# Mamba scan: the tensor engine's group sums over the states, issued in two column halves behind successive units

A Trainium2 kernel in raw Bass, reviewed for correctness before it was run.

## The reference

~~~python
import numpy as np
import jax
import jax.numpy as jnp
def _softmax(x, axis=-1):
    return jax.nn.softmax(x, axis=axis)
def _gelu(x):
    return jax.nn.gelu(x, approximate=True)
def _silu(x):
    return jax.nn.silu(x)
def _sigmoid(x):
    return jax.nn.sigmoid(x)
def _layernorm(x, axis=-1, eps=1e-05):
    m = jnp.mean(x, axis=axis, keepdims=True)
    v = jnp.var(x, axis=axis, keepdims=True)
    return (x - m) / jnp.sqrt(v + eps)
def _scatter_add(tgt, idx, src, axis=0):
    return tgt.at[idx].add(src)
def _segment_sum(src, seg, n):
    return jax.ops.segment_sum(src, seg, n)
kernel_name = 'mk_macaron_d2_jaxref_r4_6ea76e'
def setup_inputs(seed: int=0):
    np.random.seed(seed)
    _w = jnp.asarray
    def _L0_attn_setup():
        import jax, jax.numpy as jnp
        import numpy as np
        D_MODEL = 256
        N_HEADS = 16
        key = jax.random.key(seed)
        k1, k2, k3, k4 = jax.random.split(key, 4)
        B, T, D = (4, 512, D_MODEL)
        x = jax.random.normal(k1, (B, T, D), dtype=jnp.float32)
        w_qkv = jax.random.normal(k2, (D, 3 * D), dtype=jnp.float32) / np.sqrt(D)
        w_out = jax.random.normal(k3, (D, D), dtype=jnp.float32) / np.sqrt(D)
        b_out = jax.random.normal(k4, (D,), dtype=jnp.float32) * 0.01
        return {'x': x, 'w_qkv': w_qkv, 'w_out': w_out, 'b_out': b_out}
    _L0_attn_in = _L0_attn_setup()
    def _L0_ffn_setup():
        import jax, jax.numpy as jnp
        import numpy as np
        B, S, H = (4, 512, 256)
        E = 8
        GS = 2
        NG = E // GS
        F = int(H * 4 * (2.0 / 3.0))
        key = jax.random.key(seed)
        ks = jax.random.split(key, 7)
        sc_h = 1.0 / np.sqrt(H)
        sc_f = 1.0 / np.sqrt(F)
        return {'x': jax.random.normal(ks[0], (B, S, H), dtype=jnp.float32), 'Wr': jax.random.normal(ks[1], (H, E), dtype=jnp.float32) * sc_h, 'br': jnp.zeros((E,), dtype=jnp.float32), 'W_up': jax.random.normal(ks[2], (NG, H, F), dtype=jnp.float32) * sc_h, 'b_up': jax.random.normal(ks[3], (NG, F), dtype=jnp.float32) * 0.01, 'W_down': jax.random.normal(ks[4], (E, F, H), dtype=jnp.float32) * sc_f, 'b_down': jax.random.normal(ks[5], (E, H), dtype=jnp.float32) * 0.01}
    _L0_ffn_in = _L0_ffn_setup()
    def _L1_attn_setup():
        import jax, jax.numpy as jnp
        import numpy as np
        D_MODEL = 256
        D_INNER = 512
        D_STATE = 16
        D_CONV = 4
        DT_RANK = 64
        B_SZ = 2
        L_SEQ = 512
        EPS = 1e-06
        def _silu(v):
            return v * jax.nn.sigmoid(v)
        key = jax.random.key(seed)
        ks = jax.random.split(key, 9)
        def g(k, shape, scale=0.02):
            return jax.random.normal(k, shape, jnp.float32) * scale
        return {'x': jax.random.normal(ks[0], (B_SZ, L_SEQ, D_MODEL), jnp.float32), 'ln_gamma': jnp.ones((D_MODEL,), jnp.float32), 'ln_beta': jnp.zeros((D_MODEL,), jnp.float32), 'in_proj_w': g(ks[1], (2 * D_INNER, D_MODEL)), 'conv_w': g(ks[2], (D_INNER, 1, D_CONV), 0.1), 'conv_b': g(ks[3], (D_INNER,), 0.1), 'x_proj_w': g(ks[4], (DT_RANK + 2 * D_STATE, D_INNER)), 'dt_proj_w': g(ks[5], (D_INNER, DT_RANK), 0.1), 'dt_proj_b': g(ks[6], (D_INNER,), 0.1), 'A_log': jnp.log(jnp.broadcast_to(jnp.arange(1, D_STATE + 1, dtype=jnp.float32), (D_INNER, D_STATE))), 'D': jnp.ones((D_INNER,), jnp.float32), 'out_proj_w': g(ks[7], (D_MODEL, D_INNER))}
    _L1_attn_in = _L1_attn_setup()
    def _L1_ffn_setup():
        import jax, jax.numpy as jnp
        import numpy as np
        DIM = 256
        def _reference_tuple_inner(x, W_r, W_k, W_v, mu_r, mu_k):
            B, T, C = x.shape
            x_prev = jnp.concatenate([jnp.zeros((B, 1, C), x.dtype), x[:, :-1, :]], axis=1)
            xr = mu_r * x + (1.0 - mu_r) * x_prev
            xk = mu_k * x + (1.0 - mu_k) * x_prev
            r = jax.nn.sigmoid(jnp.einsum('btc,dc->btd', xr, W_r))
            k = jnp.einsum('btc,dc->btd', xk, W_k)
            k_act = jnp.square(jax.nn.relu(k))
            out = r * jnp.einsum('btc,dc->btd', k_act, W_v)
            new_state = x[:, -1, :]
            return (out, new_state)
        key = jax.random.key(seed)
        ks = jax.random.split(key, 6)
        B, T, C = (8, 512, DIM)
        x = jax.random.normal(ks[0], (B, T, C), dtype=jnp.float32)
        s = 1.0 / np.sqrt(C)
        W_r = jax.random.uniform(ks[1], (C, C), jnp.float32, -s, s)
        W_k = jax.random.uniform(ks[2], (C, C), jnp.float32, -s, s)
        W_v = jax.random.uniform(ks[3], (C, C), jnp.float32, -s, s)
        mu_r = jax.random.uniform(ks[4], (C,), jnp.float32)
        mu_k = jax.random.uniform(ks[5], (C,), jnp.float32)
        return {'x': x, 'W_r': W_r, 'W_k': W_k, 'W_v': W_v, 'mu_r': mu_r, 'mu_k': mu_k}
    _L1_ffn_in = _L1_ffn_setup()
    _d = {'L0_attn_x': _L0_attn_in['x'], 'L0_attn_w_qkv': _L0_attn_in['w_qkv'], 'L0_attn_w_out': _L0_attn_in['w_out'], 'L0_attn_b_out': _L0_attn_in['b_out'], 'L0_ffn_Wr': _L0_ffn_in['Wr'], 'L0_ffn_br': _L0_ffn_in['br'], 'L0_ffn_W_up': _L0_ffn_in['W_up'], 'L0_ffn_b_up': _L0_ffn_in['b_up'], 'L0_ffn_W_down': _L0_ffn_in['W_down'], 'L0_ffn_b_down': _L0_ffn_in['b_down'], 'L1_attn_ln_gamma': _L1_attn_in['ln_gamma'], 'L1_attn_ln_beta': _L1_attn_in['ln_beta'], 'L1_attn_in_proj_w': _L1_attn_in['in_proj_w'], 'L1_attn_conv_w': _L1_attn_in['conv_w'], 'L1_attn_conv_b': _L1_attn_in['conv_b'], 'L1_attn_x_proj_w': _L1_attn_in['x_proj_w'], 'L1_attn_dt_proj_w': _L1_attn_in['dt_proj_w'], 'L1_attn_dt_proj_b': _L1_attn_in['dt_proj_b'], 'L1_attn_A_log': _L1_attn_in['A_log'], 'L1_attn_D': _L1_attn_in['D'], 'L1_attn_out_proj_w': _L1_attn_in['out_proj_w'], 'L1_ffn_W_r': _L1_ffn_in['W_r'], 'L1_ffn_W_k': _L1_ffn_in['W_k'], 'L1_ffn_W_v': _L1_ffn_in['W_v'], 'L1_ffn_mu_r': _L1_ffn_in['mu_r'], 'L1_ffn_mu_k': _L1_ffn_in['mu_k']}
    _x0 = _d['L0_attn_x']
    _d['L0_attn_x'] = jax.random.normal(jax.random.fold_in(jax.random.key(seed), 1), (8, 1024, 256), dtype=_x0.dtype)
    del _x0
    return _d
def reference(L0_attn_x, L0_attn_w_qkv, L0_attn_w_out, L0_attn_b_out, L0_ffn_Wr, L0_ffn_br, L0_ffn_W_up, L0_ffn_b_up, L0_ffn_W_down, L0_ffn_b_down, L1_attn_ln_gamma, L1_attn_ln_beta, L1_attn_in_proj_w, L1_attn_conv_w, L1_attn_conv_b, L1_attn_x_proj_w, L1_attn_dt_proj_w, L1_attn_dt_proj_b, L1_attn_A_log, L1_attn_D, L1_attn_out_proj_w, L1_ffn_W_r, L1_ffn_W_k, L1_ffn_W_v, L1_ffn_mu_r, L1_ffn_mu_k):
    def _L0_attn_ref(x, w_qkv, w_out, b_out):
        import jax, jax.numpy as jnp
        import numpy as np
        D_MODEL = 256
        N_HEADS = 16
        B, T, D = x.shape
        h = N_HEADS
        Hd = D // h
        qkv = jnp.einsum('btd,de->bte', x, w_qkv).reshape(B, T, 3, h, Hd)
        q = jnp.transpose(qkv[:, :, 0], (0, 2, 1, 3))
        k = jnp.transpose(qkv[:, :, 1], (0, 2, 1, 3))
        v = jnp.transpose(qkv[:, :, 2], (0, 2, 1, 3))
        scale = 1.0 / jnp.sqrt(jnp.array(Hd, dtype=x.dtype))
        logits = jnp.einsum('bhqd,bhkd->bhqk', q, k) * scale
        mask = jnp.tril(jnp.ones((T, T), dtype=x.dtype))
        big_neg = jnp.array(-10000000000.0, dtype=x.dtype)
        logits = logits + (1.0 - mask)[None, None, :, :] * big_neg
        attn = jax.nn.softmax(logits, axis=-1)
        out = jnp.einsum('bhqk,bhkd->bhqd', attn, v)
        out = jnp.transpose(out, (0, 2, 1, 3)).reshape(B, T, D)
        return jnp.einsum('btd,de->bte', out, w_out) + b_out
    def _L0_ffn_ref(x, Wr, br, W_up, b_up, W_down, b_down):
        import jax, jax.numpy as jnp
        import numpy as np
        B, S, H = (4, 512, 256)
        E = 8
        GS = 2
        NG = E // GS
        F = int(H * 4 * (2.0 / 3.0))
        b, s, h = x.shape
        n_tok = b * s
        k = n_tok // E
        xf = x.reshape(n_tok, h)
        logits = xf @ Wr + br
        Sm = jax.nn.softmax(logits, axis=-1)
        G_t, idx_t = jax.lax.top_k(Sm.T, k)
        G = G_t.T
        idx = idx_t.T
        tokens = xf[idx]
        group = jnp.arange(E) // GS
        Wu = W_up[group]
        bu = b_up[group]
        mid = jax.nn.silu(jnp.einsum('keh,ehf->kef', tokens, Wu) + bu)
        out = jnp.einsum('kef,efh->keh', mid, W_down) + b_down
        y = jnp.zeros_like(xf).at[idx].add(G[..., None] * out)
        return y.reshape(b, s, h)
    def _L1_attn_ref(x, ln_gamma, ln_beta, in_proj_w, conv_w, conv_b, x_proj_w, dt_proj_w, dt_proj_b, A_log, D, out_proj_w):
        import jax, jax.numpy as jnp
        import numpy as np
        D_MODEL = 256
        D_INNER = 512
        D_STATE = 16
        D_CONV = 4
        DT_RANK = 64
        B_SZ = 2
        L_SEQ = 512
        EPS = 1e-06
        def _silu(v):
            return v * jax.nn.sigmoid(v)
        B, L, _ = x.shape
        mu = x.mean(-1, keepdims=True)
        var = x.var(-1, keepdims=True)
        h = (x - mu) / jnp.sqrt(var + EPS) * ln_gamma + ln_beta
        xz = jnp.einsum('bld,ed->bel', h, in_proj_w)
        u, z = jnp.split(xz, 2, axis=1)
        up = jnp.pad(u, ((0, 0), (0, 0), (D_CONV - 1, 0)))
        uc = jax.lax.conv_general_dilated(up, conv_w, (1,), 'VALID', dimension_numbers=('NCH', 'OIH', 'NCH'), feature_group_count=D_INNER)
        uc = _silu(uc + conv_b[None, :, None])
        x_dbl = jnp.einsum('bdl,ed->ble', uc, x_proj_w)
        dt, Bm, Cm = jnp.split(x_dbl, [DT_RANK, DT_RANK + D_STATE], axis=-1)
        delta = jnp.einsum('blr,dr->bdl', dt, dt_proj_w) + dt_proj_b[None, :, None]
        delta = jax.nn.softplus(delta)
        A = -jnp.exp(A_log)
        deltaA = jnp.exp(jnp.einsum('bdl,dn->bdln', delta, A))
        Bm = jnp.transpose(Bm, (0, 2, 1))
        Cm = jnp.transpose(Cm, (0, 2, 1))
        deltaB_u = jnp.einsum('bdl,bnl,bdl->bdln', delta, Bm, uc)
        def step(state, inp):
            dA, dBu, Ct = inp
            state = dA * state + dBu
            y = jnp.einsum('bdn,bn->bd', state, Ct)
            return (state, y)
        init = jnp.zeros((B, D_INNER, D_STATE), jnp.float32)
        _, ys = jax.lax.scan(step, init, (jnp.moveaxis(deltaA, 2, 0), jnp.moveaxis(deltaB_u, 2, 0), jnp.moveaxis(Cm, 2, 0)))
        y = jnp.moveaxis(ys, 0, 2)
        y = y + uc * D[None, :, None]
        y = y * _silu(z)
        out = jnp.einsum('bdl,ed->ble', y, out_proj_w)
        return out + x
    def _L1_ffn_ref(x, W_r, W_k, W_v, mu_r, mu_k):
        import jax, jax.numpy as jnp
        import numpy as np
        DIM = 256
        def _reference_tuple_inner(x, W_r, W_k, W_v, mu_r, mu_k):
            B, T, C = x.shape
            x_prev = jnp.concatenate([jnp.zeros((B, 1, C), x.dtype), x[:, :-1, :]], axis=1)
            xr = mu_r * x + (1.0 - mu_r) * x_prev
            xk = mu_k * x + (1.0 - mu_k) * x_prev
            r = jax.nn.sigmoid(jnp.einsum('btc,dc->btd', xr, W_r))
            k = jnp.einsum('btc,dc->btd', xk, W_k)
            k_act = jnp.square(jax.nn.relu(k))
            out = r * jnp.einsum('btc,dc->btd', k_act, W_v)
            new_state = x[:, -1, :]
            return (out, new_state)
        return _reference_tuple_inner(x, W_r, W_k, W_v, mu_r, mu_k)[0]
    x = L0_attn_x
    x = x + 0.5 * _L0_ffn_ref(_layernorm(x, axis=-1), L0_ffn_Wr, L0_ffn_br, L0_ffn_W_up, L0_ffn_b_up, L0_ffn_W_down, L0_ffn_b_down)
    x = x + _L0_attn_ref(_layernorm(x, axis=-1), L0_attn_w_qkv, L0_attn_w_out, L0_attn_b_out)
    x = x + 0.5 * _L0_ffn_ref(_layernorm(x, axis=-1), L0_ffn_Wr, L0_ffn_br, L0_ffn_W_up, L0_ffn_b_up, L0_ffn_W_down, L0_ffn_b_down)
    x = x + 0.5 * _L1_ffn_ref(_layernorm(x, axis=-1), L1_ffn_W_r, L1_ffn_W_k, L1_ffn_W_v, L1_ffn_mu_r, L1_ffn_mu_k)
    x = x + _L1_attn_ref(_layernorm(x, axis=-1), L1_attn_ln_gamma, L1_attn_ln_beta, L1_attn_in_proj_w, L1_attn_conv_w, L1_attn_conv_b, L1_attn_x_proj_w, L1_attn_dt_proj_w, L1_attn_dt_proj_b, L1_attn_A_log, L1_attn_D, L1_attn_out_proj_w)
    x = x + 0.5 * _L1_ffn_ref(_layernorm(x, axis=-1), L1_ffn_W_r, L1_ffn_W_k, L1_ffn_W_v, L1_ffn_mu_r, L1_ffn_mu_k)
    return x
_drawn_inputs = setup_inputs
def setup_inputs(seed=0):
    import zlib
    import numpy as np
    out = dict(_drawn_inputs(seed))
    spreads = {'L0_ffn_br': (0.0, 0.1),
     'L1_attn_ln_gamma': (1.0, 0.2),
     'L1_attn_ln_beta': (0.0, 0.1),
     'L1_attn_D': (1.0, 0.2)}
    factors = {}
    for name, (base, spread) in spreads.items():
        noise = np.random.default_rng([zlib.crc32(name.encode()), seed]).standard_normal(out[name].shape)
        drawn = base * np.exp(spread * noise) if base else spread * noise
        out[name] = jnp.asarray(drawn.astype(out[name].dtype))
    for name, factor in factors.items():
        out[name] = (out[name] * factor).astype(out[name].dtype)
    return out
~~~

## The kernel before

This version passed the check below.

Parts that the change does not touch are left out, as marked.

~~~python
import concourse.bass as bass
from concourse import mybir
from contextlib import ExitStack
fp32 = mybir.dt.float32
bf16 = mybir.dt.bfloat16
fp16 = mybir.dt.float16
i32 = mybir.dt.int32
ACT = mybir.ActivationFunctionType
ALU = mybir.AluOpType
AX = mybir.AxisListType
P = 128
B, L, D = 8, 1024, 256
N_TOK = B * L
LT = L // P
DH = D // P
TILES = N_TOK // P
BANK = 512
EPS = 1e-5
E, GS, F = 8, 2, 682
CAP = N_TOK // E
NG = E // GS
FT = 6
FR = F - (FT - 1) * P
ROW = D + E
HI = 64
# ... lines 26 to 42 left out
class Pool_:
# ... lines 44 to 50 left out
    def sb(self, name, shape, dt=fp32):
        return self.ctx.enter_context(self.nc.sbuf_tensor(f"{self.stage}_{name}", shape, dt))
    def ps(self, name, shape, dt=fp32):
        return self.ctx.enter_context(self.nc.psum_tensor(f"{self.stage}_{name}", shape, dt))
    def sem(self, name):
        self.all_sems.append(self.nc.alloc_semaphore(f"{self.stage}_{name}"))
# ... lines 57 to 98 left out
def moe_router(nc, tag, x_in, x_out, xn_dram, Wr, br, consts, logit, fixed, front):
    with ExitStack() as ctx:
        a = Pool_(nc, ctx, tag)
        QC = 32
        NX, NO, NN, NPS = 5, 4, 3, 8
# ... lines 104 to 129 left out
        USES = [(b, "o", k) for b in range(2) for k in range(4)] if front else []
# ... lines 131 to 139 left out
        with nc.Block() as block:
# ... lines 141 to 286 left out
            def _(dve):
                def summed(b):
                    dve.wait_ge(xb_ready, b + 1)
                    for k in range(4):
# ... lines 291 to 293 left out
                def stat(b):
                    if front:
                        summed(b)
                        dve.wait_ge(y_ready, 4 * (b + 1))
                    else:
# ... lines 299 to 343 left out
def moe_choose(nc, tag, xn_dram, logit, slots, passing, inner, ident, same16, below16, pcol, trow):
    with ExitStack() as ctx:
# ... lines 346 to 349 left out
        S = a.sb("S", [P, E, TILES])
        Srow = a.sb("Srow", [P, TILES, E])
        SvT = a.sb("SvT", [P, 4, P])
        V = a.sb("V", [P, 512])
# ... lines 354 to 370 left out
        NH_, NLO = 64, CAP // 64
        H = a.sb("H", [P, NH_, 512], bf16)
        hot = a.sb("hot", [P, NLO, 512], bf16)
        LW = a.sb("LW", [P, NLO, 2, 512], bf16)
# ... lines 375 to 388 left out
        STEPS = 30
        with nc.Block() as block:
# ... lines 391 to 419 left out
            def _(pe):
# ... lines 421 to 434 left out
                pe.wait_ge(rows_ready, NLO // 4)
                for half in range(2):
                    pe.wait_ge(hot_ready, half + 1)
                    for g in range(2):
                        for k in range(TILES // 2):
                            s, t = 2 * half + k % 2, k // 2
                            for m in range(4):
                                e = 4 * g + m
                                col = (s * E + e) * 16 + t
                                ins = pe.matmul((psI, psI2)[g][32 * m:32 * (m + 1), 0, :],
                                                LW[:, :, :, col].rearrange("p v w -> p (v w)"), H[:, :, col],
                                                start=(half == 0 and k == 0), stop=(half == 1 and k == TILES // 2 - 1))
                ins.then_inc(idx_ps, 1)
                pe.wait_ge(idx_copied, 2)
# ... lines 449 to 454 left out
            def _(dve):
# ... lines 456 to 509 left out
                for v in range(0, NLO, 4):
                    dve.tensor_tensor(LW[:, v:v + 4, 1, :], hot[:, v:v + 4, :],
                                      trow[:, :].rearrange("p (o c) -> p o c", o=1).to_broadcast([P, 4, 512]), ALU.mult)
                for half in range(2):
                    c = slice(256 * half, 256 * (half + 1))
                    for v in range(NH_):
                        ins = dve.tensor_scalar(H[:, v, c], hi[:, c], float(v), None, ALU.is_equal)
# ... lines 517 to 530 left out
def moe_ffn(nc, tag, x_out, xn_dram, wup, bu, bu_hi, Wdown, bdown, ident, slots):
    HALF, HT = 512, 4
    NT = 2 * E
    AHEAD = 4
    with ExitStack() as ctx:
# ... lines 536 to 552 left out
        PER = FT + 1
# ... lines 554 to 708 left out
NH, HD = 16, 16
GH = 4
GROUPS = B * NH // GH
HG = NH // GH
AUG = 2 * HD
PARTS = 3
QREP = (3, 2, 1)
LOADS = 16 * (2 * sum(QREP) + 1)
SK = 6 * HD
QC = AUG
# ... lines 719 to 730 left out
def qkv(nc, tag, x_in, qs, ks, vs, Wqkv, consts, group0):
    with ExitStack() as ctx:
# ... lines 733 to 736 left out
        NX = 5
# ... lines 738 to 744 left out
        NPT = 6
# ... lines 746 to 758 left out
        QP = 2 * DH * 2
# ... lines 760 to 940 left out
def attention(nc, tag, qs, ks, vs, oT, rdd, consts, group0, next_in, next_tiles):
    with ExitStack() as ctx:
# ... lines 943 to 949 left out
        NW = 4
# ... lines 951 to 956 left out
        NO = 3
# ... lines 958 to 963 left out
        NE = 3
# ... lines 965 to 975 left out
        ORDER = [(0, 0), (0, 3), (0, 1), (0, 2), (1, 0), (1, 7), (1, 1), (1, 6), (1, 2), (1, 5), (1, 3), (1, 4)]
        UNITS = [(kt, max(h * BANK, kt * P), (h + 1) * BANK) for h, kt in ORDER]
        NU = len(UNITS)
        DIAGS = [n for n, (kt, q0, _) in enumerate(UNITS) if q0 == kt * P]
        FIRSTS, LASTS = (0, 4), (3, NU - 1)
        SHARES = [[(x, c) for x in range(0, GH, c)] for c in (max(1, min(GH, BANK // (q1 - q0))) for _, q0, q1 in UNITS)]
        BEFORE = [sum(len(h) for h in SHARES[:n]) for n in range(NU + 1)]
        NS_ = BEFORE[NU]
        TILES_M = [(x, j) for j in reversed(range(LT)) for x in range(GH)]
        N_M = len(TILES_M)
        LAG = 2
        INV_AT = 24
        PARTS_AT = 2
# ... lines 989 to 994 left out
        N_USES = len(uses)
# ... lines 996 to 1003 left out
        AHEAD = 1.3
        SLOTS = [(n, x, c) for n in range(NU) for x, c in SHARES[n]]
        START = 76
# ... lines 1007 to 1024 left out
        with nc.Block() as block:
            @block.sync
            def _(sp):
# ... lines 1028 to 1035 left out
                def maxima(g):
                    n = GH * LT
                    sp.wait_ge(m_used, use_of_parts(g) + 1)
                    for p in range(PARTS):
                        sp.dma_start(qst[g % HG][SK + p:SK + p + 1, :, :].rearrange("o x (j t) -> o (x j) t", t=P),
                                     mT[p * n:(p + 1) * n, :]).then_inc(m_loaded, 16)
                def sums(g):
                    u = g % 2
                    sp.wait_ge(o_copied, 2 * (g + 1))
# ... lines 1045 to 1083 left out
                for g in range(GROUPS + 1):
                    if 1 <= g < GROUPS:
                        sums(g - 1)
                    if g + HG - 1 < GROUPS:
                        load(g + HG - 1)
# ... lines 1089 to 1276 left out
def channel_mix(nc, tag, x_in, x_out, WrT, WkT, WvT, mu, consts):
    with ExitStack() as ctx:
# ... lines 1279 to 1284 left out
        NX, NPS = 5, 8
# ... lines 1286 to 1309 left out
        USES = [(0, "t", k) for k in range(4)]
# ... lines 1311 to 1515 left out
DI, NS, TAPS, DTR = 512, 16, 4, 64
IT_ = DI // P
XR = DTR + 2 * NS
EPS2 = 1e-6
DG = 32
NB = P // DG
NQ = NS // NB
UPB = IT_ * NQ * NB
TWICE = 7
T_B, T_U = 8, 12
# ... lines 1526 to 1531 left out
MADE_FIRST = [(n, c) for n in range(NS) for c in range(LT) if due(n, c) < UPB]
FIRST = [(n, sum(m == n for m, c in MADE_FIRST)) for n in range(NS) if (n, 0) in MADE_FIRST]
def mamba_inputs(nc, tag, x_in, x_res, dd, dud, bcd, ucd, zsd, w, consts, early, tail):
    with ExitStack() as ctx:
        a = Pool_(nc, ctx, tag)
        ident, gsum, aneg, ct, dlt0, duT0, bt0 = (early[n] for n in ("ident", "gsum", "aneg", "ct", "dlt0", "duT0", "bt0"))
        slot = early["diag"][:, :, :, :].rearrange("p n c q -> p n (c q)")
        def over(n, parts):
# ... lines 1540 to 1550 left out
        NX, NCV, NPS, NDU = 3, 3, 4, 3
# ... lines 1552 to 1588 left out
        USES = [(0, "t", 0), (0, "t", 1)]
# ... lines 1590 to 1599 left out
        LAST_BY_POOL = 1
        BY_DVE_FIRST = FIRST[0:9]
        def by_dve(b, j):
            return b == B - 1 and j != LAST_BY_POOL
        def summed(b, j):
            return dl_last if by_dve(b, j) else dl_ready
        def multiplied(b, j):
# ... lines 1607 to 1611 left out
        def deltas(eng, b, j):
            n = IT_ * b + j
            eng.wait_ge(ln_ready, n + 1)
            eng.wait_ge(pos_ready, n + 1)
            eng.tensor_tensor(dl[b % 2][j][:, :], pos[j][:, :], dl[b % 2][j][:, :], ALU.add).then_inc(summed(b, j), 1)
            eng.wait_ge(summed(b, j), made(b, j))
            if n == IT_ * B - 1:
                eng.wait_ge(zs_stored[3], 16 * B)
# ... lines 1620 to 1622 left out
        with nc.Block() as block:
            @block.sync
            def _(sp):
# ... lines 1626 to 1642 left out
                load(2)
                sp.dma_start(gsum[:, :], consts["gsum"]).then_inc(scan_loaded, 16)
                sp.dma_start(aneg[:, :], w["alog"]).then_inc(scan_loaded, 16)
                residual(0)
                residual(1)
                for b in range(B):
# ... lines 1649 to 1667 left out
                    if b == B - 1:
                        sp.wait_ge(z_ready, IT_ * B)
                        for k in range(NB):
                            sp.dma_start(dlt0[DG * k:DG * (k + 1), :, :],
                                         dd[0][0:P, :].rearrange("(r d) t -> d r t", d=DG)).then_inc(dlt_loaded, 16)
                    if b:
                        deltas(b - 1, IT_ - 1)
# ... lines 1675 to 1677 left out
                    if b == B - 1:
                        sp.wait_ge(dl_stored[0], 16 * IT_ * (B // 2))
                        for g in range(NQ):
                            for k in range(NB):
                                n = NS + NB * g + k
                                sp.dma_start(ct[DG * k:DG * (k + 1), g, :],
                                             bcd[0][n:n + 1, :].to_broadcast([DG, L])).then_inc(ct_loaded, 16)
                for j in range(IT_):
                    deltas(B - 1, j)
                sp.wait_ge(scan_loaded, 32)
                sp.wait_ge(dlt_loaded, 16 * NB)
                sp.wait_ge(ct_loaded, 16 * NB * NQ)
                sp.wait_ge(xr_stored, 16 * B)
                sp.wait_ge(xd_stored, 32 * B)
# ... lines 1692 to 1983 left out
def mamba_scan(nc, tag, dd, dud, bcd, yd, early, tail):
    NC = L // P
    LAG_ = 4
    SU = NQ * NB
    RING = 4
    BY_DVE = ()
    with ExitStack() as ctx:
        a = Pool_(nc, ctx, tag)
        ident, gsum, aneg, diag, ct = (early[n] for n in ("ident", "gsum", "aneg", "diag", "ct"))
        bt = [early["bt0"], a.sb("bt1", [P, NC, NS])]
        dlt = [early["dlt0"], early["dlt1"]]
        duT = [early["duT0"][:, :, :], early["work0"][:, :].rearrange("p (c d) -> p c d", d=P)]
        du, ys = early["work1"], early["work2"]
        hs = [a.sb(f"hs{k}", [P, L]) for k in range(RING)]
        hc = [a.sb(f"hc{k}", [P, L]) for k in range(2 * NB - 1)] + [early["hc7"]]
        psB = [a.ps(f"psB{k}", [P, L]) for k in range(3)]
        psY = a.ps("psY", [P, L])
        ct_loaded = a.sems("ct_loaded", NQ)
        dlt_loaded, du_loaded = a.sems("dlt_loaded"), a.sem("du_loaded")
        turned, turn_copied = a.sem("turned"), a.sem("turn_copied")
        diag_ready, zeroed = a.sem("diag_ready"), a.sem("zeroed")
        dA_ready, dB_ready, scanned, weighed = a.sem("dA_ready"), a.sem("dB_ready"), a.sem("scanned"), a.sem("weighed")
        weighed_dve = a.sem("weighed_dve")
        summed, ys_ready, ys_stored, passed = a.sem("summed"), a.sem("ys_ready"), a.sem("ys_stored"), a.sem("passed")
        SCANNED0, WEIGHED0, SUMMED0, YS0 = 4, 10, 2, 1
        BEFORE = 1
        BY_POOL = UPB - len(BY_DVE)
# ... lines 2011 to 2016 left out
        BLOCKS = [[(n, c) for n in range(NS) for c in range(NC) if due(n, c) == k] for k in range(2 * UPB)]
        assert all(n < 3 * NB or m >= 3 * NB for at in BLOCKS for (m, c), (n, d) in zip(at, at[1:]))
        TURN_AT = {T_B: 0, **{SU * j + T_U: j + 1 for j in range(IT_)}}
        TURNS = len(TURN_AT)
        def turn_count(t, last):
            return 2 + t - (1 if last else 0)
        def order(last):
            out = []
            for k in range(UPB):
                out.append(("unit", k))
                if k in TURN_AT and not (last and TURN_AT[k] in (0, IT_)):
                    out.append(("turn", TURN_AT[k]))
            return out
        def sequences(eng, step):
            with eng.Fori(0, B // 2 - 1) as i:
                for u in range(2):
                    step(2 * i + u, u, False)
            step(B - 2, 0, False)
            step(B - 1, 1, True)
        with nc.Block() as block:
            @block.sync
            def _(sp):
                sp.sem_inc(du_loaded, 16)
                sp.sem_inc(dlt_loaded[0], 16 * NB)
                for g in range(NQ):
                    sp.sem_inc(ct_loaded[g], 16 * NB)
                def deltas(b, j, k):
                    sp.dma_start(dlt[j % 2][DG * k:DG * (k + 1), :, :],
                                 dd[b][j * P:(j + 1) * P, :].rearrange("(r d) t -> d r t", d=DG)).then_inc(dlt_loaded[j % 2], 16)
                def weights(b, g):
                    for k in range(NB):
                        n = NS + NB * g + k
                        sp.dma_start(ct[DG * k:DG * (k + 1), g, :],
                                     bcd[b][n:n + 1, :].to_broadcast([DG, L])).then_inc(ct_loaded[g], 16)
                def inputs(b, j, count):
                    hold(sp, turned, count, passed)
                    sp.dma_start(du[:, :], dud[b][j * P:(j + 1) * P, :]).then_inc(du_loaded, 16)
                def step(b, u, last):
                    for j in range(IT_):
                        s = SU * j
                        more = j < IT_ - 1 or not last
                        rows_first = j == 0 and not last
                        if rows_first:
                            hold(sp, turned, TURNS * b + 2, passed)
                            sp.dma_start(du[0:NS, :], bcd[b + 1][0:NS, :]).then_inc(du_loaded, 16)
                        elif more:
                            inputs(b + (j + 1) // IT_, (j + 1) % IT_, TURNS * b + turn_count(j + 1, last))
                        if more:
                            for k in range(NB):
                                if rows_first and k == NB - 1:
                                    inputs(b, 1, TURNS * b + turn_count(1, last))
                                hold(sp, scanned, SCANNED0 + UPB * b + s + 3 * k, passed)
                                deltas(b + (j + 1) // IT_, (j + 1) % IT_, k)
                    if not last:
                        for g in range(NQ):
                            hold(sp, weighed, pool_count(b, SU * (IT_ - 1) + NB * (g + 1) - 1), passed)
                            weights(b + 1, g)
                dl_stored, du_stored = tail[0:2], tail[2:5]
                for v in range(2):
                    sp.wait_ge(dl_stored[v], 16 * IT_ * (B // 2))
                for v in range(3):
                    sp.wait_ge(du_stored[v], 16 * len(range(v, IT_ * B, 3)))
                sequences(sp, step)
            @block.scalar
            def _(act):
                act.sem_inc(ys_ready, YS0)
                act.sem_inc(ys_stored, 16)
                act.sem_inc(turn_copied, 2)
                act.sem_inc(diag_ready, sum(c == NC - 1 for n, c in MADE_FIRST))
                def block_(n, c, u):
                    ins = act.activation(diag[:, place(n, u), c, :], ident[:, :], ACT.Copy, scale=bt[u][:, c, n:n + 1])
                    if c == NC - 1:
                        ins.then_inc(diag_ready, 1)
                def out(b, j):
                    s = IT_ * b + j
                    act.wait_ge(summed, SUMMED0 + BEFORE + NQ * (s + 1))
                    act.wait_ge(ys_stored, 16 * (s + 2))
                    act.copy(ys[:, :], psY[:, :]).then_inc(ys_ready, 1)
                    hold(act, ys_ready, YS0 + s + 2, passed)
                    act.dma_start(yd[b + 1][j * P:(j + 1) * P, :], ys[:, :]).then_inc(ys_stored, 16)
                def step(b, u, last):
                    slot = {t: (i + 2) % 3 for i, (kind, t) in enumerate(order(last)) if kind == "turn"}
                    for j in range(IT_):
                        act.wait_ge(dlt_loaded[j % 2], 64 * (2 * b + j // 2 + 1))
                        for q in range(SU):
                            k = SU * j + q
                            was = (k - RING) % UPB
                            back = 0 if k >= RING else 1
                            if was in BY_DVE:
                                act.wait_ge(weighed_dve, dve_count(b, was) - len(BY_DVE) * back)
                            else:
                                act.wait_ge(weighed, pool_count(b, was) - BY_POOL * back)
                            act.activation(hs[k % RING][:, :], dlt[j % 2][:, q % NB, :], ACT.Exp,
                                           scale=aneg[:, k:k + 1]).then_inc(dA_ready, 1)
                            t = TURN_AT.get(k - 1)
                            if t in slot:
                                act.wait_ge(turned, TURNS * b + turn_count(t, last) + 1)
                                if t == 0:
                                    act.copy(bt[1 - u][:, :, :].rearrange("p c n -> p (c n)"),
                                             psB[slot[t]][:, 0:NC * NS]).then_inc(turn_copied, 1)
                                    act.wait_ge(turn_copied, TURNS * b + turn_count(t, last) + 1)
                                else:
                                    act.copy(duT[t % 2][:, :, :].rearrange("p c d -> p (c d)"),
                                             psB[slot[t]][:, :]).then_inc(turn_copied, 1)
                            if q == 5:
                                out(b if j else b - 1, (j - 1) % IT_)
                            for i, (n, c) in enumerate(BLOCKS[k + UPB]):
                                if n >= 3 * NB and i == 0:
                                    act.wait_ge(dB_ready, UPB * b + 1)
                                block_(n, c, u)
                            if not last:
                                for i, (n, c) in enumerate(BLOCKS[k]):
                                    if n >= TWICE and i == 0:
                                        act.wait_ge(dB_ready, UPB * b + SU * (IT_ - 1) + NB * (n // NB + 1))
                                    block_(n, c, 1 - u)
                sequences(act, step)
                out(B - 1, IT_ - 1)
                act.wait_ge(ys_stored, 16 * (IT_ * B + 2))
            @block.tensor
            def _(pe):
                pe.sem_inc(turned, 2)
                pe.sem_inc(summed, SUMMED0)
                def turn_b(s, loads):
                    hold(pe, du_loaded, 16 * loads, passed)
                    for c in range(NC):
                        ins = pe.transpose(psB[s][:, c * NS:(c + 1) * NS], du[0:NS, c * P:(c + 1) * P], ident[0:NS, 0:NS])
                    ins.then_inc(turned, 1)
                def turn_u(s, src):
                    for c in range(NC):
                        ins = pe.transpose(psB[s][:, c * P:(c + 1) * P], src[:, c * P:(c + 1) * P], ident[:, :])
                    ins.then_inc(turned, 1)
                def unit(k, s, u, j):
                    g, r = k % SU // NB, k % NB
                    for c in range(NC):
                        for m in range(NB):
                            ins = pe.matmul(psB[s][DG * m:DG * (m + 1), c * P:(c + 1) * P],
                                            duT[j % 2][:, c, DG * r:DG * (r + 1)],
                                            diag[:, place(NB * g + m, u), c, :], start=True, stop=True)
                    ins.then_inc(dB_ready, 1)
                def sums(b, G):
                    g = G % NQ
                    pe.wait_ge(weighed, pool_count(b, NB * G + NB - 1))
                    if any(NB * G <= d < NB * (G + 1) for d in BY_DVE):
                        pe.wait_ge(weighed_dve, dve_count(b, NB * G + NB - 1))
                    if g == 0:
                        pe.wait_ge(ys_ready, YS0 + IT_ * b + G // NQ + 1)
                    for c in range(0, L, BANK):
                        for r in range(NB):
                            ins = pe.matmul(psY[DG * r:DG * (r + 1), c:c + BANK], gsum[:, :],
                                            hc[NB * (g % 2) + r][:, c:c + BANK], start=(g == 0), stop=(g == NQ - 1))
                    ins.then_inc(summed, 1)
                def step(b, u, last):
                    uses = order(last)
                    before = order(False)
                    for i, (kind, x) in enumerate(uses):
                        s = (i + 2) % 3
                        was, y = uses[i - 3] if i >= 3 else before[i - 3]
                        back = 0 if i >= 3 else 1
                        if was == "unit":
                            pe.wait_ge(scanned, SCANNED0 + UPB * b - UPB * back + y + 1)
                        else:
                            pe.wait_ge(turn_copied, TURNS * b - TURNS * back + turn_count(y, last and not back) + 1)
                        if kind == "turn":
                            loads = TURNS * b + turn_count(x, last)
                            if x:
                                hold(pe, du_loaded, 16 * loads, passed)
                                turn_u(s, du)
                            else:
                                turn_b(s, loads)
                            continue
                        j, q = x // SU, x % SU
                        if q == 0:
                            pe.wait_ge(turn_copied, TURNS * b + (turn_count(j, last) + 1 if j else 2))
                        if j == 0 and q % NB == 0:
                            pe.wait_ge(diag_ready, NS * b + NB * (q // NB + 1))
                        unit(x, s, u, j)
                        G = (x - LAG_ - NB + 1) // NB
                        if (x - LAG_ - NB + 1) % NB == 0:
                            sums(b if G >= 0 else b - 1, G % (UPB // NB))
                none = early["zero"][:, :].bitcast(bf16)
                for c in range(0, L, BANK):
                    pe.matmul(psY[:, c:c + BANK], none[:, 0:P],
                              none.rearrange("p (o q) -> p o q", o=1).to_broadcast([P, 2, 2 * P]), start=True, stop=False)
                sequences(pe, step)
                sums(B - 1, UPB // NB - 1)
            @block.vector
            def _(dve):
                dve.sem_inc(scanned, SCANNED0)
                def product(b, k):
                    g, r = k % SU // NB, k % NB
                    dve.wait_ge(summed, SUMMED0 + BEFORE + UPB // NB * b + k // NB - 1)
                    dve.wait_ge(ct_loaded[g], 64 * (b + 1))
                    dve.wait_ge(scanned, SCANNED0 + UPB * b + k + 1)
                    dve.tensor_tensor(hc[NB * (g % 2) + r][:, :], hs[k % RING][:, :], ct[:, g, :], ALU.mult).then_inc(weighed_dve, 1)
                def step(b, u, last):
                    for k in range(UPB):
                        dve.wait_ge(dA_ready, UPB * b + k + 1)
                        dve.wait_ge(dB_ready, UPB * b + k + 1)
                        s = {x: (i + 2) % 3 for i, (kind, x) in enumerate(order(last)) if kind == "unit"}[k]
                        dve.tensor_tensor_scan(hs[k % RING][:, :], hs[k % RING][:, :], psB[s][:, :], 0.0, ALU.mult,
                                               ALU.add).then_inc(scanned, 1)
                        if k - 1 in BY_DVE:
                            product(b, k - 1)
                sequences(dve, step)
            @block.gpsimd
            def _(pool):
                pool.sem_inc(weighed, WEIGHED0 - 1)
                for k in range(NB, 2 * NB):
                    if k == 2 * NB - 1:
                        pool.wait_ge(tail[3], 16 * len(range(1, IT_ * B, 3)))
                    pool.memset(hc[k][:, :], 0.0).then_inc(zeroed, 1)
                pool.wait_ge(zeroed, NB)
                pool.sem_inc(weighed, 1)
                def step(b, u, last):
                    for k in range(UPB):
                        g, r = k % SU // NB, k % NB
                        if k < SU and r == 0:
                            pool.wait_ge(ct_loaded[g], 64 * (b + 1))
                        if r == 0:
                            pool.wait_ge(summed, SUMMED0 + BEFORE + UPB // NB * b + k // NB - 1)
                        if k in BY_DVE:
                            continue
                        pool.wait_ge(scanned, SCANNED0 + UPB * b + k + 1)
                        pool.tensor_tensor(hc[NB * (g % 2) + r][:, :], hs[k % RING][:, :], ct[:, g, :], ALU.mult).then_inc(weighed, 1)
                sequences(pool, step)
def mamba_mix(nc, tag, x_res, yd, ucd, zsd, w_outT, d_vec, x_out, WrT, WkT, WvT, mu, consts):
    with ExitStack() as ctx:
        a = Pool_(nc, ctx, tag)
        ident = a.sb("ident", [P, P])
        w = a.sb("w", [P, IT_, D])
        dv = a.sb("dv", [P, IT_])
        wr, wk, wv = (a.sb(n, [P, DH, D]) for n in ("wr", "wk", "wv"))
        mus = a.sb("mus", [P, 2, DH])
        omu = a.sb("omu", [P, 2, DH])
        neg_half = a.sb("neg_half", [P, LT])
        NX, NPS = 4, 8
        g = [a.sb(f"g{u}", [P, IT_, L]) for u in range(2)]
        uc = [a.sb(f"uc{j}", [P, L]) for j in range(IT_)]
        zs = [a.sb(f"zs{j}", [P, L]) for j in range(IT_)]
        xt = [a.sb(f"xt{u}", [P, LT, D]) for u in range(NX)]
        xn = a.sb("xn", [P, LT, D])
        xT = a.sb("xT", [P, DH, 1 + L])
        stats = a.sb("stats", [P, LT, 6])
        mv = a.sb("mv", [P, LT, 2])
        veps = a.sb("veps", [P, LT])
        rstd = a.sb("rstd", [P, LT])
        before = a.sb("before", [P, 2, DH, L])
        mix = a.sb("mix", [P, 2, DH, L])
        kr = [a.sb(f"kr{c}", [P, BANK]) for c in range(4)]
        ka = a.sb("ka", [P, DH, L])
        sg = a.sb("sg", [P, LT // 2, BANK])
        y = a.sb("y", [P, LT // 2, BANK])
        xo = [a.sb(f"xo{u}", [P, LT // 2, BANK]) for u in range(2)]
        ps = [a.ps(f"ps{k}", [P, BANK]) for k in range(NPS)]
        w_loaded, mu_loaded, ident_loaded, mix_w_loaded = (a.sem(n) for n in ("w_loaded", "mu_loaded", "ident_loaded", "mix_w_loaded"))
        dv_loaded, omu_ready, fills_ready = a.sem("dv_loaded"), a.sem("omu_ready"), a.sem("fills_ready")
        g_loaded = [a.sems(f"g_loaded{u}", IT_) for u in range(2)]
        uc_loaded, zs_loaded = a.sems("uc_loaded", IT_), a.sems("zs_loaded", IT_)
        x_loaded, xo_stored = a.sems("x_loaded", NX), a.sems("xo_stored")
        skip_ready, gated, o_ready, sum_ready = (a.sem(n) for n in ("skip_ready", "gated", "o_ready", "sum_ready"))
        bn_ready, stats_ready, veps_ready, rstd_ready = (a.sem(n) for n in ("bn_ready", "stats_ready", "veps_ready", "rstd_ready"))
        xn_ready, t_ready, xT_ready = a.sem("xn_ready"), a.sem("t_ready"), a.sem("xT_ready")
        before_ready, mix_ready = a.sem("before_ready"), a.sem("mix_ready")
        k_ready, kr_ready, ka_ready = a.sem("k_ready"), a.sem("kr_ready"), a.sem("ka_ready")
        r_ready, sg_ready, v_ready, y_ready = a.sem("r_ready"), a.sem("sg_ready"), a.sem("v_ready"), a.sem("y_ready")
        xo_ready = a.sem("xo_ready")
        USES = [(0, kind, k) for kind in "ot" for k in range(4)]
        for b_ in range(B):
            USES += [(b_, kind, k) for kind in "kr" for k in range(4)]
            USES += [(1, "o", k) for k in range(4) if b_ == 0]
            for k in range(4):
                USES += [(b_, "v", k)]
                USES += [(b_ + 2, "o", k)] if b_ + 2 < B else []
                USES += [(b_ + 1, "t", h) for h in range(4) if k == 0 and b_ + 1 < B]
        order_of = {use: i for i, use in enumerate(USES)}
        def bank(b, kind, k):
            return ps[order_of[(b, kind, k)] % NPS]
        with nc.Block() as block:
            @block.sync
            def _(sp):
                def load(b):
                    u = b % NX
                    if b >= NX:
                        sp.wait_ge(xo_ready, 4 * (b - NX + 1))
                    if b >= 2:
                        sp.wait_ge(o_ready, 4 * (b - 1))
                    if b:
                        for j in range(IT_):
                            sp.dma_start(g[b % 2][:, j, :], yd[b][j * P:(j + 1) * P, :]).then_inc(g_loaded[b % 2][j], 16)
                    for j in range(IT_):
                        if b:
                            sp.wait_ge(skip_ready, IT_ * (b - 1) + j + 1)
                            sp.wait_ge(gated, IT_ * (b - 1) + j + 1)
                        else:
                            sp.dma_start(g[0][:, j, :], yd[0][j * P:(j + 1) * P, :]).then_inc(g_loaded[0][j], 16)
                        sp.dma_start(uc[j][:, :], ucd[b][j * P:(j + 1) * P, :]).then_inc(uc_loaded[j], 16)
                        sp.dma_start(zs[j][:, :], zsd[b][j * P:(j + 1) * P, :]).then_inc(zs_loaded[j], 16)
                    sp.dma_start(xt[u][:, :, :], rows(x_res, b)).then_inc(x_loaded[u], 16)
                for b in range(3):
                    load(b)
                for b in range(B):
                    if b + 3 < B:
                        load(b + 3)
                    sp.wait_ge(xo_ready, 4 * (b + 1))
                    sp.dma_start(rows(x_out, b), xo[b % 2][:, :, :].rearrange("p c (j d) -> p (c j) d", d=D)).then_inc(xo_stored[b % 2], 16)
                for u in range(2):
                    sp.wait_ge(xo_stored[u], 16 * (B // 2))
            @block.gpsimd
            def _(pool):
                pool.memset(neg_half[:, :], -0.5).then_inc(fills_ready, 1)
                pool.memset(xT[:, :, 0:1], 0.0).then_inc(fills_ready, 1)
                pool.memset(xo[0][:, 0, :], 0.0).then_inc(fills_ready, 1)
                pool.wait_ge(fills_ready, 3)
                def gates(b):
                    for j in range(IT_):
# ... lines 2332 to 2404 left out
            def _(dve):
                dve.wait_ge(dv_loaded, 16)
                def skips(b):
                    for j in range(IT_):
                        dve.wait_ge(g_loaded[b % 2][j], 16 * (b // 2 + 1))
                        dve.wait_ge(uc_loaded[j], 16 * (b + 1))
                        dve.scalar_tensor_tensor(g[b % 2][:, j, :], uc[j][:, :], dv[:, j:j + 1], g[b % 2][:, j, :],
                                                 ALU.mult, ALU.add).then_inc(skip_ready, 1)
                def summed(b, k):
                    if k == 0:
                        dve.wait_ge(x_loaded[b % NX], 16 * (b // NX + 1))
# ... lines 2416 to 2449 left out
                for k in range(4):
                    summed(0, k)
                gathered(0)
                normed(0)
# ... lines 2454 to 2456 left out
                for k in range(4):
                    summed(1, k)
                gathered(1)
                for b in range(B):
# ... lines 2461 to 2466 left out
                    for c in range(4):
# ... lines 2468 to 2475 left out
                        if b + 2 < B:
                            summed(b + 2, c)
                    if b + 2 < B:
                        gathered(b + 2)
# ... lines 2480 to 2548 left out
def constants():
# ... lines 2550 to 2554 left out
    return {
# ... lines 2556 to 2560 left out
        "pick": (p[:, None] == AUG * (p[None, :] // AUG) + HD).astype(np.float32),
        "gsum": (p[:, None] % DG == p[None, :DG]).astype(np.float32),
        "pcol": p[:, None].astype(np.float32),
        "trow": np.broadcast_to((4 * c + s).astype(np.dtype("bfloat16")), (P, 512)).copy(),
    }
def laid_out(inputs):
# ... lines 2567 to 2588 left out
    out["d_vec"] = tiles(m["D"])
    out["alog"] = m["A_log"].reshape(IT_, NB, DG, NQ, NB).transpose(4, 2, 0, 3, 1).reshape(P, UPB)
    return {k: np.ascontiguousarray(v) for k, v in out.items()}
def build(nc, x, out, w, c):
    def dram(name, shape, dt=fp32):
        return nc.dram_tensor(name, shape, dt).ap()
# ... lines 2595 to 2620 left out
    with ExitStack() as ctx:
        a = Pool_(nc, ctx, "n")
        early = {n: a.sb(n, shape) for n, shape in (
            ("ident", [P, P]), ("gsum", [P, DG]), ("aneg", [P, UPB]), ("diag", [P, NS + TWICE, LT, P]), ("ct", [P, NQ, L]),
            ("dlt0", [P, NB, L]), ("zero", [P, P]), ("duT0", [P, LT, P]), ("bt0", [P, LT, NS]),
            ("dlt1", [P, NB, L]), ("work0", [P, L]), ("work1", [P, L]), ("work2", [P, L]), ("hc7", [P, L]))}
# ... lines 2627 to 2630 left out
def kernel(**inputs):
# ... lines 2632 to 2636 left out
    def given(name, a):
        arrays[name] = np.ascontiguousarray(a)
        return nc.dram_tensor(name, a.shape, mybir.dt.from_np(a.dtype), kind="ExternalInput").ap()
    c = {n: given("c_" + n, a) for n, a in constants().items()}
    w = {n: given("w_" + n, a) for n, a in laid_out(inputs).items()}
    out = nc.dram_tensor("out", [N_TOK, D], fp32, kind="ExternalOutput").ap()
# ... lines 2643 to 2646 left out
~~~

## The change

In `mamba_scan` the tensor engine adds four weighed products per group into `psY` with eight matmuls issued in one burst after every fourth unit. The change gives `sums` a column argument, so that the first 512 columns follow one unit and the other 512 follow the next. The shorter bursts should hold up the next unit's `dB_ready` less, and so keep the scans on the vector engine fed. `summed` still counts once per group, on the second half, and the epilogue issues both halves of the last group.

~~~diff
--- before.py
+++ after.py
@@ -2152,20 +2152,20 @@
                             ins = pe.matmul(psB[s][DG * m:DG * (m + 1), c * P:(c + 1) * P],
                                             duT[j % 2][:, c, DG * r:DG * (r + 1)],
                                             diag[:, place(NB * g + m, u), c, :], start=True, stop=True)
                     ins.then_inc(dB_ready, 1)
-                def sums(b, G):
+                def sums(b, G, c):
                     g = G % NQ
                     pe.wait_ge(weighed, pool_count(b, NB * G + NB - 1))
                     if any(NB * G <= d < NB * (G + 1) for d in BY_DVE):
                         pe.wait_ge(weighed_dve, dve_count(b, NB * G + NB - 1))
                     if g == 0:
                         pe.wait_ge(ys_ready, YS0 + IT_ * b + G // NQ + 1)
-                    for c in range(0, L, BANK):
-                        for r in range(NB):
-                            ins = pe.matmul(psY[DG * r:DG * (r + 1), c:c + BANK], gsum[:, :],
-                                            hc[NB * (g % 2) + r][:, c:c + BANK], start=(g == 0), stop=(g == NQ - 1))
-                    ins.then_inc(summed, 1)
+                    for r in range(NB):
+                        ins = pe.matmul(psY[DG * r:DG * (r + 1), c:c + BANK], gsum[:, :],
+                                        hc[NB * (g % 2) + r][:, c:c + BANK], start=(g == 0), stop=(g == NQ - 1))
+                    if c:
+                        ins.then_inc(summed, 1)
                 def step(b, u, last):
                     uses = order(last)
                     before = order(False)
                     for i, (kind, x) in enumerate(uses):
@@ -2190,16 +2190,18 @@
                         if j == 0 and q % NB == 0:
                             pe.wait_ge(diag_ready, NS * b + NB * (q // NB + 1))
                         unit(x, s, u, j)
                         G = (x - LAG_ - NB + 1) // NB
-                        if (x - LAG_ - NB + 1) % NB == 0:
-                            sums(b if G >= 0 else b - 1, G % (UPB // NB))
+                        half = (x - LAG_ - NB + 1) % NB
+                        if half < 2:
+                            sums(b if G >= 0 else b - 1, G % (UPB // NB), BANK * half)
                 none = early["zero"][:, :].bitcast(bf16)
                 for c in range(0, L, BANK):
                     pe.matmul(psY[:, c:c + BANK], none[:, 0:P],
                               none.rearrange("p (o q) -> p o q", o=1).to_broadcast([P, 2, 2 * P]), start=True, stop=False)
                 sequences(pe, step)
-                sums(B - 1, UPB // NB - 1)
+                for c in range(0, L, BANK):
+                    sums(B - 1, UPB // NB - 1, c)
             @block.vector
             def _(dve):
                 dve.sem_inc(scanned, SCANNED0)
                 def product(b, k):
~~~

## The check

The check is the build for the chip, then a run in the instruction-level simulator with its race detector on. The run must end, and the outputs must be finite and agree with the reference within bounds. The ways it can end:

A. it passes
B. a data race: two accesses to the same memory (SBUF, PSUM or DRAM) that nothing orders, a PSUM bank conflict among them
C. a semaphore race: a wait that different increments can meet, or an increment or clear that is not ordered with a wait and can change what the wait sees
D. deadlock or hang: instructions wait on each other for ever, whether the build finds the cycle, the simulator stops, or the run times out
E. NaN or inf turns up in an output or on the way
F. wrong values: finite, but they differ from the reference by more than the check allows
G. a read of memory that was never written or still holds another tile's data, or an access out of bounds
H. the build refuses the kernel: no space, an operand or instruction that the hardware rules do not allow, or a check of the builder such as low-precision accumulation
I. the chip stops the program with an error

## The review, before the run

Constants: `NB`=4, `NQ`=4, `SU`=16, `UPB`=64, `LAG_`=4, so G = (x-7)//4 and half = (x-7)%4. There are 16 groups per sequence.

**Schedule at the seams (least trusted).** Before the change, sums ran at x = 3, 7, ..., 63. At x=3 the group was -1, that is group 15 of the previous sequence. Now half 0 runs at those x and half 1 at x+1, so group 14's second half falls at x=64, which is x=0 of the next sequence. There (0-7)//4 = -2 and (0-7)%4 = 1, giving `sums(b - 1, 14, 512)`. Between sequences this is right. The first and last sequences have no such neighbour.

**First trip, b=0, x=0.** After `unit(0)` the PE issues `sums(-1, 14, 512)`. Here g = 2, so the moving operands are `hc[0..3][:, 512:1024]`.
- Gpsimd zeroes only `for k in range(NB, 2 * NB)`, that is `hc[4..7]`, enough for the old prologue sum of group 15.
- `hc[0..3]` are new tensors of this stage. Their first writer is the product for k=0..3.
- The body of `pool_count` is not shown. From `WEIGHED0`=10 and its uses, the wait is 10-64+60 = 6, already met by `pool.sem_inc(weighed, WEIGHED0 - 1)`, which gives 9.
- Product 0 needs scan 0, which waits for `dB_ready` from `unit(0)`. The PE goes straight from that unit to the sum, so the read of `hc[0]` comes before its first write. These bytes are unwritten or belong to an earlier stage's tensor.

**Race on the same buffers.** Gpsimd's k=0 product waits for `summed` >= 3+0-1 = 2 (the initial value) and for `scanned`. Neither orders it after the PE's stray read of `hc[0]`. If the read is tolerated, this pair is a data race.

**Count of `summed`.** The stray half has c=512, so it increments.
- Old: 2 initial, 3 after the prologue group 15, 4 after group 0.
- New: 3 after x=0, 4 after x=4, 5 after group 0.
- `SUMMED0` and `BEFORE` are unchanged, so every wait but those met by the initial 2 and that of the last `out` passes one group early.
- Gpsimd at k=8 waits for 4 before overwriting `hc[0]`. That now holds before group 0's second half, issued after unit 8, has read it.
- `out(0, 0)` waits for 7, reached after group 2, so ScalarE may copy `psY` while the PE adds group 3. The Trainium skill's PSUM page says that such same-bank, same-quadrant overlap is not arbitrated and raises an error.

**Last trip.** At x=63 only `sums(7, 14, 0)` runs. The epilogue calls group 15 for both columns, and nothing issues `sums(7, 14, 512)`. Columns 512..1023 of the last inner block lose states 8 to 11 in batch 7, a wrong value if the run got that far. The missing increment cancels the extra one: the total stays 2+1+128 = 131, which `out(B - 1, IT_ - 1)` waits for. No hang follows.

**Safe.**
- Within a sequence, both halves of a group run in order, and the next group starts three units after the second half.
- Each half covers one 2 KiB bank; `start` at g=0 concerns only that bank and the written quadrant, so splitting by columns breaks no accumulation.
- The `none` matmuls write both banks of `psY` before the first accumulation.
- Any garbage accumulated by the stray sum leaves through `out(-1, 3)` into `yd[0]`, apparently a spare block; group 0's `start` then overwrites `psY`.
- `ys_ready` is waited on by both halves at g=0. The second wait is redundant.
- `psB` rotation, `turned`, `diag_ready` and the DMA counts are untouched. Shapes and dtypes are as before.

The stray read comes earliest in time. The race is the alternative if the simulator accepts stale bytes in `hc[0..3]`.

A 2%, B 36%, C 1%, D 1%, E 3%, F 3%, G 53%, H 1%, I 0%

Forecast: G.

## The result

The version read memory that it had not written, or went out of bounds.

~~~text
RuntimeError: Attempt to read data for sbuf tensor s2_hc0 (id: 314) accessed memory that's potentially conflicting with
  - s1_uc1 (line 52, 
~~~

## The repair

A later version passed the same check. Against the failing version:

~~~diff
--- before.py
+++ after.py
@@ -2186,20 +2186,22 @@
                             continue
                         j, q = x // SU, x % SU
                         if q == 0:
                             pe.wait_ge(turn_copied, TURNS * b + (turn_count(j, last) + 1 if j else 2))
                         if j == 0 and q % NB == 0:
                             pe.wait_ge(diag_ready, NS * b + NB * (q // NB + 1))
                         unit(x, s, u, j)
                         G = (x - LAG_ - NB + 1) // NB
                         half = (x - LAG_ - NB + 1) % NB
-                        if half < 2:
+                        if half < 2 and x > 0:
                             sums(b if G >= 0 else b - 1, G % (UPB // NB), BANK * half)
+                        if half == 0 and x == UPB - 1:
+                            sums(b, G, BANK)
                 none = early["zero"][:, :].bitcast(bf16)
                 for c in range(0, L, BANK):
                     pe.matmul(psY[:, c:c + BANK], none[:, 0:P],
                               none.rearrange("p (o q) -> p o q", o=1).to_broadcast([P, 2, 2 * P]), start=True, stop=False)
                 sequences(pe, step)
                 for c in range(0, L, BANK):
                     sums(B - 1, UPB // NB - 1, c)
             @block.vector
             def _(dve):
~~~

## Why

**The fault.** The change issues a group's two column halves after successive units:

`half = (x - LAG_ - NB + 1) % NB`
`if half < 2:`
`sums(b if G >= 0 else b - 1, G % (UPB // NB), BANK * half)`

With `LAG_`=4 and `NB`=4 the offset is x-7. Before the change a sum was issued only when (x-7)%4 was 0, so x = 3, 7, ..., 63. The only group carried over a sequence boundary was then group 15, at x=3.

The second halves fall at x = 0, 4, ..., 60. At x=0, -7//4 = -2 and -7%4 = 1, so the call is `sums(b - 1, 14, 512)`. In the first sequence b is 0, and group 14 of a sequence -1 does not exist.

**How the message arises.**
- For group 14, g = 14%4 = 2 and `NB * (g % 2)` = 0. The operands are therefore `hc[0]` to `hc[3]`, and r=0 reads `hc[0]`, the tensor the tool names.
- The prologue was built for group 15, where g=3. `for k in range(NB, 2 * NB)` zeroes only `hc[4]` to `hc[7]`.
- The first writers of `hc[0]` to `hc[3]` are the products of units 0 to 3. Products 1 to 3 need `dB_ready` from units that follow the stray sum in PE order, so they cannot come first. Product 0 starts only after `unit(0)` and a scan, while the PE goes straight on to the sum.
- The bytes of `s2_hc0` overlap those of `s1_uc1`, so the simulator refuses the read.

**Two further consequences of the same schedule, neither reached by the run.**
- The second half of group 14 always fell to the next sequence. The last sequence has none, and the epilogue issues only group 15. Batch 7 would lose states 8 to 11 in columns 512 to 1023 of the last inner block.
- The stray half also increments `summed`, which then runs one group early. `out(0, 0)` waits for 7, which is reached after group 2 rather than group 3.

**The repair.** `if half < 2 and x > 0:` removes the call at x=0 in every sequence, and with it the stray read and the extra early increment.

`if half == 0 and x == UPB - 1:` followed by `sums(b, G, BANK)` issues that half in its own sequence: 63-7 = 56, so G is 14 and the column is 512. The last sequence then has it too.

Both lines are needed. Each sequence now increments `summed` at x = 4, 8, ..., 60 (15 times) and once at x=63, so 16 times. With the 2 initial counts and the epilogue's 1 the total is 2+128+1 = 131, which the final `out` waits for. With the guard alone the total would be at most 2+120+1 = 123, and that wait would never be met (not run).

The repair cures the fault: the only group of sequence -1 still summed is group 15, whose operands `hc[4]` to `hc[7]` the prologue zeroes, and every real group is summed over both halves. The test `half == 0` is redundant at x=63. The zeroing of `hc[4]` to `hc[7]`, the `none` matmuls and the epilogue loop are not touched by the repair.

**Not settled.** The message is cut off and gives no trip; the first sequence follows from the arithmetic. The body of `pool_count` is left out, so the value that let the stray sum through its `weighed` wait is not shown. No run shows what the early counts or the missing half would have done.

## On a chip

Yes. The missing half of group 14 in the last sequence would leave finite wrong values on any machine, and the early `summed` would let ScalarE copy `psY` while the PE may still be adding, an overlap that the Trainium skill's PSUM page says is not arbitrated and raises an error; this rests on the code's schedule and that page, not on a run. The stray read itself would only feed stale bytes into a sum that `out(-1, 3)` sends to `yd[0]`, apparently a spare block, and that group 0's `start` overwrites.

## The review in hindsight

The review was right on the letter and the cause. The deciding step was to evaluate the new condition at x=0, "(0-7)//4 = -2 and (0-7)%4 = 1", and then to follow group 14 to `hc[0..3]` and hold that against the loop that zeroes only `hc[4..7]`. It also found the missing half on the last trip, which the repair's second line supplies, and saw that the extra and the missing increment cancel in the total.

One argument was weaker than it could have been. "The PE goes straight from that unit to the sum, so the read of `hc[0]` comes before its first write" is a matter of timing: product 0 needs only `unit(0)`, which precedes the sum, so nothing orders the two. For `hc[1]` to `hc[3]` the order is fixed, because their first products need units that the PE issues after the stray sum. That would have settled an early read of `hc[1]` to `hc[3]` without timing.

## What to carry to other kernels

When lagged work in a software pipeline is split or moved by a step, evaluate its index formula at the first and last trips with real numbers, including floor division and modulo of negative values. Compare every group that the first trip reaches back to with what the prologue zeroes, and every group that the last trip leaves over with what the epilogue issues. Count semaphores point by point as well as in total: here an extra increment at the start and a missing one at the end gave the expected sum.
